# Longer peeled prologue for the pipelined attention loop, with job tables for projections, transposes and sums rescheduled across all engines

A Trainium2 kernel in raw Bass, reviewed for correctness before it was run.

## The reference

~~~python
import numpy as np
import jax
import jax.numpy as jnp
def _softmax(x, axis=-1):
    return jax.nn.softmax(x, axis=axis)
def _gelu(x):
    return jax.nn.gelu(x, approximate=True)
def _silu(x):
    return jax.nn.silu(x)
def _sigmoid(x):
    return jax.nn.sigmoid(x)
def _layernorm(x, axis=-1, eps=1e-05):
    m = jnp.mean(x, axis=axis, keepdims=True)
    v = jnp.var(x, axis=axis, keepdims=True)
    return (x - m) / jnp.sqrt(v + eps)
def _scatter_add(tgt, idx, src, axis=0):
    return tgt.at[idx].add(src)
def _segment_sum(src, seg, n):
    return jax.ops.segment_sum(src, seg, n)
kernel_name = 'mk_macaron_d1_jaxref_r8_7b8f40'
def setup_inputs(seed: int=0):
    np.random.seed(seed)
    _w = jnp.asarray
    def _L0_attn_setup():
        import jax, jax.numpy as jnp
        import numpy as np
        B, N, D = (2, 256, 128)
        H, DH = (16, 64)
        SOFTCLAMP = 50.0
        SCALE = DH ** (-0.5)
        key = jax.random.key(seed)
        ks = jax.random.split(key, 5)
        std = D ** (-0.5)
        return {'x': jax.random.normal(ks[0], (B, N, D), dtype=jnp.float32), 'Wq': jax.random.normal(ks[1], (H * DH, D), dtype=jnp.float32) * std, 'Wk': jax.random.normal(ks[2], (H * DH, D), dtype=jnp.float32) * std, 'Wv': jax.random.normal(ks[3], (H * DH, D), dtype=jnp.float32) * std, 'Wo': jax.random.normal(ks[4], (D, H * DH), dtype=jnp.float32) * std}
    _L0_attn_in = _L0_attn_setup()
    def _L0_ffn_setup():
        import jax, jax.numpy as jnp
        import numpy as np
        EPS = 1e-08
        def _ternary_linear(x, w):
            alpha = jnp.mean(jnp.abs(w))
            w_t = jnp.sign(w) * (jnp.abs(w) > 0.5 * alpha).astype(w.dtype)
            w_q = w + jax.lax.stop_gradient(w_t - w)
            d = x.shape[-1]
            rms = jnp.sqrt(jnp.sum(x * x, axis=-1, keepdims=True)) / jnp.sqrt(jnp.asarray(d, x.dtype))
            x_norm = x / (rms + EPS)
            return jnp.einsum('bsd,fd->bsf', x_norm, w_q)
        key = jax.random.key(seed)
        k1, k2, k3 = jax.random.split(key, 3)
        d_model, d_ff = (128, 512)
        B, S = (4, 512)
        x = jax.random.normal(k1, (B, S, d_model), dtype=jnp.float32)
        w_up = jax.random.normal(k2, (d_ff, d_model), dtype=jnp.float32) * 0.02
        w_down = jax.random.normal(k3, (d_model, d_ff), dtype=jnp.float32) * 0.02
        return {'x': x, 'w_up': w_up, 'w_down': w_down}
    _L0_ffn_in = _L0_ffn_setup()
    _d = {'L0_attn_x': _L0_attn_in['x'], 'L0_attn_Wq': _L0_attn_in['Wq'], 'L0_attn_Wk': _L0_attn_in['Wk'], 'L0_attn_Wv': _L0_attn_in['Wv'], 'L0_attn_Wo': _L0_attn_in['Wo'], 'L0_ffn_w_up': _L0_ffn_in['w_up'], 'L0_ffn_w_down': _L0_ffn_in['w_down']}
    _x0 = _d['L0_attn_x']
    _d['L0_attn_x'] = jax.random.normal(jax.random.fold_in(jax.random.key(seed), 1), (1, 2048, 128), dtype=_x0.dtype)
    del _x0
    return _d
def reference(L0_attn_x, L0_attn_Wq, L0_attn_Wk, L0_attn_Wv, L0_attn_Wo, L0_ffn_w_up, L0_ffn_w_down):
    def _L0_attn_ref(x, Wq, Wk, Wv, Wo):
        import jax, jax.numpy as jnp
        import numpy as np
        B, N, D = (2, 256, 128)
        H, DH = (16, 64)
        SOFTCLAMP = 50.0
        SCALE = DH ** (-0.5)
        b, n, _ = x.shape
        q = jnp.einsum('bnd,fd->bnf', x, Wq).reshape(b, n, H, DH).transpose(0, 2, 1, 3)
        k = jnp.einsum('bnd,fd->bnf', x, Wk).reshape(b, n, H, DH).transpose(0, 2, 1, 3)
        v = jnp.einsum('bnd,fd->bnf', x, Wv).reshape(b, n, H, DH).transpose(0, 2, 1, 3)
        sim = jnp.einsum('bhid,bhjd->bhij', q, k) * SCALE
        sim = SOFTCLAMP * jnp.tanh(sim / SOFTCLAMP)
        causal = jnp.tril(jnp.ones((n, n), dtype=bool))
        sim = jnp.where(causal, sim, jnp.finfo(sim.dtype).min)
        attn = jax.nn.softmax(sim, axis=-1)
        out = jnp.einsum('bhij,bhjd->bhid', attn, v)
        out = out.transpose(0, 2, 1, 3).reshape(b, n, H * DH)
        return jnp.einsum('bnf,df->bnd', out, Wo)
    def _L0_ffn_ref(x, w_up, w_down):
        import jax, jax.numpy as jnp
        import numpy as np
        EPS = 1e-08
        def _ternary_linear(x, w):
            alpha = jnp.mean(jnp.abs(w))
            w_t = jnp.sign(w) * (jnp.abs(w) > 0.5 * alpha).astype(w.dtype)
            w_q = w + jax.lax.stop_gradient(w_t - w)
            d = x.shape[-1]
            rms = jnp.sqrt(jnp.sum(x * x, axis=-1, keepdims=True)) / jnp.sqrt(jnp.asarray(d, x.dtype))
            x_norm = x / (rms + EPS)
            return jnp.einsum('bsd,fd->bsf', x_norm, w_q)
        h = jax.nn.gelu(_ternary_linear(x, w_up), approximate=False)
        return _ternary_linear(h, w_down)
    x = L0_attn_x
    x = x + 0.5 * _L0_ffn_ref(_layernorm(x, axis=-1), L0_ffn_w_up, L0_ffn_w_down)
    x = x + _L0_attn_ref(_layernorm(x, axis=-1), L0_attn_Wq, L0_attn_Wk, L0_attn_Wv, L0_attn_Wo)
    x = x + 0.5 * _L0_ffn_ref(_layernorm(x, axis=-1), L0_ffn_w_up, L0_ffn_w_down)
    return x
_drawn_inputs = setup_inputs
def setup_inputs(seed=0):
    import zlib
    import numpy as np
    out = dict(_drawn_inputs(seed))
    spreads = {}
    factors = {}
    for name, (base, spread) in spreads.items():
        noise = np.random.default_rng([zlib.crc32(name.encode()), seed]).standard_normal(out[name].shape)
        drawn = base * np.exp(spread * noise) if base else spread * noise
        out[name] = jnp.asarray(drawn.astype(out[name].dtype))
    for name, factor in factors.items():
        out[name] = (out[name] * factor).astype(out[name].dtype)
    return out
~~~

## The kernel before

This version passed the check below.

~~~python
from contextlib import ExitStack
import concourse.bass as bass
from concourse import mybir
ALU = mybir.AluOpType
ACT = mybir.ActivationFunctionType
F32 = mybir.dt.float32
F32R = mybir.dt.float32r
P = 128
CH = 512
TPC = CH // P
LEAD = 4
AHEAD = 2
PBUF = 5
ROT = 6
def causal_units(chunks):
    units = []
    for c in reversed(range(chunks)):
        units += [(c, TPC * c + k, P * k) for k in range(TPC)]
        units += [(c, jt, 0) for jt in reversed(range(TPC * c))]
    return units
def bass_macaron_block(nc: bass.Bass, x, wq, wk, wv, wo, w_up, w_down, out):
    _, N, D = x.shape
    F = w_up.shape[0]
    HDH = wq.shape[0]
    DH = 64
    PAIRS = HDH // P
    TILES = N // P
    CHUNKS = N // CH
    FT = F // P
    LN_EPS, RMS_EPS = 1e-5, 1e-8
    SOFTCLAMP = 50.0
    SCALE = DH ** -0.5
    assert D == P and N % CH == 0 and HDH % P == 0 and P == 2 * DH and F % P == 0 and CHUNKS == 4
    UNITS_OF = causal_units(CHUNKS)
    UNITS = len(UNITS_OF)
    first_unit = {c: min(u for u, x_ in enumerate(UNITS_OF) if x_[0] == c) for c in range(CHUNKS)}
    last_unit = {c: max(u for u, x_ in enumerate(UNITS_OF) if x_[0] == c) for c in range(CHUNKS)}
    rank = {c: CHUNKS - 1 - c for c in range(CHUNKS)}
    diag_rank = {}
    for u, (c, jt, _) in enumerate(UNITS_OF):
        if jt >= TPC * c:
            diag_rank[u] = len(diag_rank) + 1
    DIAGS = len(diag_rank)
    POOL_SUMS = (7, 9, 12, 14, 20, 22, 24, 26, 32, 34)
    JOBS = [
        (8, "WT", 0, 1), (10, "WoT", 0, 0), (12, "K", 3, 1), (14, "V", 3, 1), (16, "Q", 3, 1), (18, "den", 3, 0),
        (20, "K", 2, 1), (22, "out", 3, 0), (23, "V", 2, 1), (26, "Q", 2, 1), (30, "den", 2, 0), (31, "K", 1, 1),
        (33, "out", 2, 0), (34, "V", 1, 1), (35, "Q", 1, 1), (38, "den", 1, 0), (40, "K", 0, 1), (41, "out", 1, 0),
        (42, "den", 0, 0), (43, "V", 0, 1), (44, "Q", 0, 1), (45, "out", 0, 0),
    ]
    FIRST_JOBS = [(-1, "xa", 3, 0), (-1, "WT", 0, 0), (-1, "xa", 2, 0), (-1, "K", 3, 0), (-1, "Q", 3, 0),
                  (-1, "xa", 1, 0), (-1, "V", 3, 0), (-1, "K", 2, 0), (-1, "xa", 0, 0),
                  (0, "V", 2, 0), (1, "K", 1, 0), (2, "Q", 2, 0), (3, "V", 1, 0), (4, "Q", 1, 0), (4, "K", 0, 0),
                  (5, "V", 0, 0), (5, "Q", 0, 0)]
    LAST_JOBS = [(10, "WoT", 0, 0), (18, "den", 3, 0), (22, "out", 3, 0), (26, "fin", 3, 0), (30, "den", 2, 0),
                 (33, "out", 2, 0), (36, "fin", 2, 0), (38, "den", 1, 0), (UNITS, "out", 1, 0), (UNITS, "den", 0, 0),
                 (UNITS, "fin", 1, 0), (UNITS, "out", 0, 0), (UNITS, "fin", 0, 0)]
    ORDER = list(reversed(range(CHUNKS)))
    CHAIN = {"K": 1, "Q": 1, "WT": 1, "den": 3}
    NJ, NFJ = len(JOBS), len(FIRST_JOBS)
    NC = sum(CHAIN.get(j[1], 0) for j in JOBS)
    NFC = sum(CHAIN.get(j[1], 0) for j in FIRST_JOBS)
    assert NJ % 2 == 0 and len(JOBS) == len(LAST_JOBS) + 9 and JOBS == sorted(JOBS, key=lambda j: j[0])
    with ExitStack() as ctx:
        def sb(name, shape, dt=F32):
            return ctx.enter_context(nc.sbuf_tensor(name, shape, dt))
        def sem(name):
            return ctx.enter_context(nc.semaphore(name))
        psum = ctx.enter_context(nc.psum_tensor("psum", [P, 8, CH], F32))
        ident = sb("ident", [P, P])
        ones = sb("ones", [P, P])
        causal = sb("causal", [P, 2, P])
        X = sb("X", [P, TILES, D])
        w_up_nat = sb("w_up_nat", [P, FT, D])
        w_dn_nat = sb("w_dn_nat", [P, F])
        tern_neg = sb("tern_neg", [P, F])
        w_up_t = sb("w_up_t", [P, F], F32R)
        w_dn_t = sb("w_dn_t", [P, FT, D], F32R)
        abs_sum = sb("abs_sum", [P, 2])
        thr = sb("thr", [P, 4])
        stats = sb("stats", [P, TILES, 6])
        mv = sb("mv", [P, TILES, 2])
        root_in = sb("root_in", [P, 2, TILES])
        root_out = sb("root_out", [P, 2, TILES])
        small = sb("small", [P, TILES])
        scale_t = sb("scale_t", [P, TILES])
        shift_t = sb("shift_t", [P, TILES])
        xn = sb("xn", [P, 4, TPC, D])
        xaT = sb("xaT", [P, N])
        yT = sb("yT", [P, N])
        Qs = sb("Qs", [P, 2, N], F32R)
        K1 = sb("K1", [P, 2, N], F32R)
        K2 = sb("K2", [P, 2, N], F32R)
        V = sb("V", [P, TILES, P])
        clamped = sb("clamped", [P, 2, 2, CH])
        probs = sb("probs", [P, PBUF, 2, CH])
        psums = sb("psums", [P, 2, 2, CH])
        den_t = sb("den_t", [P, CH])
        den_r = sb("den_r", [P, CH // 32])
        den_b = sb("den_b", [P, CH])
        rden = sb("rden", [P, CH])
        OT = sb("OT", [P, 2, CH])
        raw_qkv = sb("raw_qkv", [P, 3, D])
        raw_o = sb("raw_o", [P, P])
        WTh = sb("WTh", [P, 2, P], F32R)
        WTl = sb("WTl", [P, 2, P], F32R)
        WvT = sb("WvT", [P, P])
        xah = sb("xah", [P, N], F32R)
        xal = sb("xal", [P, N], F32R)
        WoT = sb("WoT", [P, D])
        xh = K1[:, 0, 0:2 * CH].rearrange("p (b n) -> p b n", b=2)
        xl = K1[:, 1, 0:2 * CH].rearrange("p (b n) -> p b n", b=2)
        hh, hl = ([T[:, part, :].rearrange("p (f n) -> p f n", f=FT) for T in (Qs, K2)] for part in range(2))
        h = probs[:, 0:4, :, :].rearrange("p a b n -> p (a b) n").rearrange("p (b f) n -> p b f n", b=2)
        hsq = [clamped[:, :, :, :].rearrange("p a b n -> p (a b) n"), psums[:, :, :, :].rearrange("p a b n -> p (a b) n")]
        consts_ready = sem("consts_ready")
        x_loaded = [sem(f"x_loaded{c}") for c in range(CHUNKS)]
        ffn_w_loaded = sem("ffn_w_loaded")
        vstep = sem("vstep")
        gstep = sem("gstep")
        abs_summed = sem("abs_summed")
        thr_summed = sem("thr_summed")
        tern_ready = sem("tern_ready")
        tern_turned = sem("tern_turned")
        tern_stored = sem("tern_stored")
        root_asked = sem("root_asked")
        root_done = sem("root_done")
        xn_ready = sem("xn_ready")
        xn_turned = sem("xn_turned")
        xh_ready = sem("xh_ready")
        xl_ready = sem("xl_ready")
        up_done = sem("up_done")
        gelu_done = sem("gelu_done")
        sq_done = sem("sq_done")
        h_split = sem("h_split")
        down_done = sem("down_done")
        ss_done = sem("ss_done")
        yT_stored = sem("yT_stored")
        y_turned = sem("y_turned")
        x_updated = sem("x_updated")
        yT_cleared = sem("yT_cleared")
        scale_ready = sem("scale_ready")
        xa_ready = sem("xa_ready")
        xah_stored = sem("xah_stored")
        xaT_stored = sem("xaT_stored")
        raw_loaded = sem("raw_loaded")
        raw_o_loaded = sem("raw_o_loaded")
        side_done = sem("side_done")
        side_taken = sem("side_taken")
        vchain = sem("vchain")
        k_swapped = sem("k_swapped")
        scored = sem("scored")
        clamp_done = sem("clamp_done")
        exp_done = sem("exp_done")
        masked = sem("masked")
        summed = sem("summed")
        pv_done = sem("pv_done")
        normed = sem("normed")
        out_stored = sem("out_stored")
        x_v = x[0].rearrange("(t p) d -> p t d", p=P)
        out_v = out[0].rearrange("(t p) d -> p t d", p=P)
        wqkv_rows = [w.rearrange("(a p) d -> a p d", p=P) for w in (wq, wk, wv)]
        wo_cols = wo.rearrange("d (a f) -> a d f", f=P)
        def S(slot):
            return psum[:, 2 * slot:2 * slot + 2, :]
        def O(q):
            return psum[:, 4 + q % 2, :]
        def side(i, first=False):
            return psum[:, 6 + (i if first else i + NFJ) % 2, :]
        Y_BANK, SS_BANK = psum[:, 6, :], psum[:, 7, :]
        block = ctx.enter_context(nc.Block())
        @block.sync
        def _(sp):
            for c in range(CHUNKS):
                sp.dma_start(X[:, TPC * c:TPC * (c + 1), :], x_v[:, TPC * c:TPC * (c + 1), :]).then_inc(x_loaded[c], 16)
            def load_qkv(pair):
                for i, w in enumerate(wqkv_rows):
                    sp.dma_start(raw_qkv[:, i, :], w[pair]).then_inc(raw_loaded, 16)
            def swap_k(pair, c, taken):
                sp.wait_ge(side_taken, taken)
                sp.wait_ge(k_swapped, (pair * CHUNKS + rank[c]) * 32)
                cols = slice(CH * c, CH * (c + 1))
                sp.dma_start(K2[DH:P, :, cols].bitcast(F32), K1[0:DH, :, cols].bitcast(F32)).then_inc(k_swapped, 16)
                sp.dma_start(K2[0:DH, :, cols].bitcast(F32), K1[DH:P, :, cols].bitcast(F32)).then_inc(k_swapped, 16)
            load_qkv(0)
            sp.dma_start(raw_o[:, :], wo_cols[0]).then_inc(raw_o_loaded, 16)
            for i, (_, kind, c, _) in enumerate(FIRST_JOBS):
                if kind == "K":
                    swap_k(0, c, i + 1)
            with sp.Fori(0, PAIRS - 1) as p:
                load_qkv(p + 1)
                for i, (_, kind, c, nxt) in enumerate(JOBS):
                    if kind == "K":
                        swap_k(p + 1, c, p * NJ + NFJ + i + 1)
                    if kind == "WoT":
                        sp.wait_ge(side_taken, p * NJ + NFJ + i + 1)
                        sp.dma_start(raw_o[:, :], wo_cols[p + 1]).then_inc(raw_o_loaded, 16)
            for r, c in enumerate(ORDER):
                sp.wait_ge(x_updated, CHUNKS + 1 + r)
                sp.dma_start(out_v[:, TPC * c:TPC * (c + 1), :], X[:, TPC * c:TPC * (c + 1), :]).then_inc(out_stored, 16)
            sp.wait_ge(out_stored, 16 * CHUNKS)
        @block.tensor
        def _(pe):
            pe.wait_ge(consts_ready, 3)
            pe.wait_ge(abs_summed, 4)
            pe.matmul(SS_BANK[:, 0:2], ones[:, :], abs_sum[:, :], start=True, stop=True).then_inc(thr_summed, 1)
            pe.wait_ge(tern_ready, 2)
            for f in range(FT):
                pe.transpose(psum[:, 0, P * f:P * (f + 1)], w_up_nat[:, f, :], ident[:, :])
            for f in range(FT):
                last = pe.transpose(psum[:, 1, P * f:P * (f + 1)], w_dn_nat[:, P * f:P * (f + 1)], ident[:, :])
            last.then_inc(tern_turned, 1)
            pe.wait_ge(tern_stored, 2)
            def turn_xn(n, free):
                pe.wait_ge(xn_ready, n + 1)
                if free is not None:
                    pe.wait_ge(*free)
                for t in range(TPC):
                    last = pe.transpose(psum[:, n % 2, P * t:P * (t + 1)], xn[:, n % 2, t, :], ident[:, :])
                last.then_inc(xn_turned, 1)
            def ffn(k):
                b = CHUNKS * k
                def turn(c):
                    n = b + c
                    turn_xn(n, (xl_ready, b + c - 1) if c >= 2 else None)
                turn(0)
                for c in range(CHUNKS):
                    if c + 1 < CHUNKS:
                        turn(c + 1)
                    pe.wait_ge(xl_ready, b + c + 1)
                    pe.wait_ge(xh_ready, b + c + 1)
                    for f in range(FT):
                        if c > 0:
                            pe.wait_ge(gelu_done, FT * (b + c - 1) + f + 1)
                        bank = psum[:, 2 + f, :]
                        w = w_up_t[:, P * f:P * (f + 1)]
                        pe.matmul(bank, w, xh[:, c % 2, :], start=True, stop=False)
                        pe.matmul(bank, w, xl[:, c % 2, :], start=False, stop=True).then_inc(up_done, 1)
                    if c > 0:
                        down(b, c - 1)
                    if c > 1:
                        sum_h(b, c - 2)
                down(b, CHUNKS - 1)
                sum_h(b, CHUNKS - 2)
                sum_h(b, CHUNKS - 1)
                for r in range(CHUNKS):
                    turn_y(b, r)
            def down(b, c):
                if c > 0:
                    pe.wait_ge(yT_stored, b + c)
                for f in range(FT):
                    pe.wait_ge(h_split, FT * (b + c) + f + 1)
                    w = w_dn_t[:, f, :]
                    pe.matmul(Y_BANK, w, hh[c % 2][:, f, :], start=(f == 0), stop=False)
                    last = pe.matmul(Y_BANK, w, hl[c % 2][:, f, :], start=False, stop=(f == FT - 1))
                last.then_inc(down_done, 1)
            def sum_h(b, c):
                pe.wait_ge(gstep, 3 * (b + c + 1))
                for t in range(TPC):
                    i = TPC * c + t
                    last = pe.matmul(SS_BANK[:, i:i + 1], hsq[c % 2][:, 0, P * t:P * (t + 1)], ones[:, 0:1],
                                     start=True, stop=True)
                last.then_inc(ss_done, 1)
            def turn_y(b, r):
                c = ORDER[r]
                pe.wait_ge(yT_stored, b + c + 1)
                if r >= 2:
                    pe.wait_ge(x_updated, b + r - 1)
                turn_tokens(psum[:, r % 2, :], c).then_inc(y_turned, 1)
            def turn_tokens(bank, c):
                for t in range(TPC):
                    last = pe.transpose(bank[:, P * t:P * (t + 1)],
                                        yT[:, CH * c + P * t:CH * c + P * (t + 1)], ident[:, :])
                return last
            ffn(0)
            def job(i_in, base, entry, pair, first=False):
                _, kind, c, _ = entry
                bank = side(i_in, first)
                cols = slice(CH * c, CH * (c + 1))
                if not first:
                    pe.wait_ge(side_taken, base + i_in - 1)
                elif i_in > 1:
                    pe.wait_ge(side_taken, i_in - 1)
                if kind in "KQ":
                    w = slice("QK".index(kind), "QK".index(kind) + 1)
                    pe.matmul(bank, WTh[:, w, :], xah[:, cols], start=True, stop=False)
                    pe.matmul(bank, WTh[:, w, :], xal[:, cols], start=False, stop=False)
                    last = pe.matmul(bank, WTl[:, w, :], xah[:, cols], start=False, stop=True)
                elif kind == "V":
                    for t in range(TPC):
                        a = CH * c + P * t
                        last = pe.matmul(bank[:, P * t:P * (t + 1)], xaT[:, a:a + P], WvT[:, :],
                                         start=True, stop=True)
                elif kind == "WT":
                    pe.wait_ge(raw_loaded, (pair + 1) * 48)
                    for i in range(3):
                        last = pe.transpose(bank[:, P * i:P * (i + 1)], raw_qkv[:, i, :], ident[:, :])
                elif kind == "WoT":
                    pe.wait_ge(raw_o_loaded, (pair + 1) * 16)
                    last = pe.transpose(bank[:, 0:P], raw_o[:, :], ident[:, :])
                elif kind == "xa":
                    pe.wait_ge(xa_ready, rank[c] + 1)
                    for t in range(TPC):
                        last = pe.transpose(bank[:, P * t:P * (t + 1)], xn[:, rank[c], t, :], ident[:, :])
                elif kind == "fin":
                    out_i = next(i for i, e in enumerate(LAST_JOBS) if e[1:3] == ("out", c))
                    pe.wait_ge(side_taken, base + out_i + 1)
                    last = turn_tokens(bank, c)
                elif kind == "den":
                    pe.wait_ge(summed, pair * UNITS + last_unit[c] + 1)
                    for a in range(2):
                        last = pe.matmul(bank[DH * a:DH * (a + 1), :], ones[:, 0:DH], psums[:, rank[c] % 2, a, :],
                                         start=True, stop=True)
                elif kind == "out":
                    pe.wait_ge(normed, pair * CHUNKS + rank[c] + 1)
                    last = pe.matmul(bank, WoT[:, :], OT[:, rank[c] % 2, :], start=True, stop=True)
                last.then_inc(side_done, 1)
            def first_use(jt, c):
                return jt % TPC == (0 if jt >= TPC * c else TPC - 1)
            def score(pair, u, need=None, fresh=False):
                c, jt, off = UNITS_OF[u]
                slot = u % 2
                if not (fresh and u < 2):
                    pe.wait_ge(clamp_done, pair * UNITS + u - 1)
                if need is not None:
                    pe.wait_ge(side_taken, need)
                if c == CHUNKS - 1 and first_use(jt, c):
                    pe.wait_ge(k_swapped, (pair * CHUNKS + rank[jt // TPC] + 1) * 32)
                for a in range(2):
                    o = S(slot)[:, a, off:CH]
                    q = Qs[:, a, CH * c + off:CH * (c + 1)]
                    pe.matmul(o, K1[:, a, P * jt:P * (jt + 1)], q, start=True, stop=False)
                    last = pe.matmul(o, K2[:, a, P * jt:P * (jt + 1)], q, start=False, stop=True)
                last.then_inc(scored, 1)
            def attend(pair, u, need=None, fresh=False):
                c, jt, off = UNITS_OF[u]
                first, last_one = u == first_unit[c], u == last_unit[c]
                if u in diag_rank:
                    pe.wait_ge(masked, pair * DIAGS + diag_rank[u])
                else:
                    pe.wait_ge(exp_done, pair * UNITS + u + 1)
                if first and not fresh and rank[c] != 1:
                    pe.wait_ge(normed, pair * CHUNKS + rank[c] - 1)
                if need is not None:
                    pe.wait_ge(side_taken, need)
                for a in range(2):
                    o = O(rank[c])[DH * a:DH * (a + 1), off:CH]
                    last = pe.matmul(o, V[:, jt, DH * a:DH * (a + 1)], probs[:, u % PBUF, a, off:CH],
                                     start=first, stop=last_one)
                last.then_inc(pv_done, 1)
            def two_slots(pair, s, jobs, base):
                now = [(i, e) for i, e in enumerate(jobs) if e[0] in (s, s + 1)]
                for i, e in now:
                    if e[1] == "den":
                        job(i, base, e, pair)
                for u in (s + LEAD, s + LEAD + 1):
                    if u < UNITS:
                        score(pair, u)
                    elif jobs is not LAST_JOBS:
                        score(pair + 1, u - UNITS)
                for i, e in now:
                    if e[1] != "den":
                        job(i, base, e, pair + 1 if e[3] else pair)
                for v in (s, s + 1):
                    attend(pair + v // UNITS, v % UNITS)
            def first_two_slots(s):
                def after(kind, c):
                    return 1 + next(i for i, e in enumerate(FIRST_JOBS) if e[1:3] == (kind, c))
                for u in (s + LEAD, s + LEAD + 1):
                    k_chunk = {0: 3, TPC: 2, 2 * TPC: 1}.get(u)
                    score(0, u, k_chunk and after("K", k_chunk), True)
                for i, e in enumerate(FIRST_JOBS):
                    if e[0] in (s, s + 1):
                        job(i, 0, e, 0, first=True)
                for v in (s, s + 1):
                    v_chunk = {0: 3, TPC: 2}.get(v)
                    attend(0, v, v_chunk and after("V", v_chunk), True)
            for i, e in enumerate(FIRST_JOBS):
                if e[0] < 0:
                    job(i, 0, e, 0, first=True)
            for u in range(LEAD):
                score(0, u, 5 if u == 0 else None, fresh=True)
            for s in range(0, ROT, 2):
                first_two_slots(s)
            with pe.Fori(0, PAIRS - 1) as p:
                for s in range(ROT, ROT + UNITS, 2):
                    two_slots(p, s, JOBS, p * NJ + NFJ)
            for s in range(ROT, UNITS, 2):
                two_slots(PAIRS - 1, s, LAST_JOBS, (PAIRS - 1) * NJ + NFJ)
            for i, e in enumerate(LAST_JOBS):
                if e[0] >= UNITS:
                    job(i, (PAIRS - 1) * NJ + NFJ, e, PAIRS - 1)
            ffn(1)
        @block.scalar
        def _(act):
            def roots(n):
                act.wait_ge(root_asked, n + 1)
                act.activation(root_out[:, :, :], root_in[:, :, :], ACT.Sqrt).then_inc(root_done, 1)
            def high_part(b, c):
                act.wait_ge(xn_turned, b + c + 1)
                if c >= 2:
                    act.wait_ge(up_done, FT * (b + c - 1))
                act.copy(xh[:, c % 2, :], psum[:, c % 2, :]).then_inc(xh_ready, 1)
            def ffn(k):
                b = CHUNKS * k
                high_part(b, 0)
                for c in range(CHUNKS):
                    if c + 1 < CHUNKS:
                        high_part(b, c + 1)
                    for f in range(FT):
                        act.wait_ge(up_done, FT * (b + c) + f + 1)
                        if c >= 2:
                            act.wait_ge(h_split, FT * (b + c - 2) + f + 1)
                            act.wait_ge(sq_done, FT * (b + c - 2) + f + 1)
                        act.activation(h[:, c % 2, f, :], psum[:, 2 + f, :], ACT.Gelu).then_inc(gelu_done, 1)
                    if c > 0:
                        store_y(b, c - 1)
                    for f in range(FT):
                        act.wait_ge(gelu_done, FT * (b + c) + f + 1)
                        if c >= 2 and f == 0:
                            act.wait_ge(ss_done, b + c - 1)
                        o = hsq[c % 2][:, f, :]
                        act.activation(o, h[:, c % 2, f, :], ACT.Square).then_inc(sq_done, 1)
                store_y(b, CHUNKS - 1)
            def store_y(b, c):
                act.wait_ge(down_done, b + c + 1)
                act.copy(yT[:, CH * c:CH * (c + 1)], Y_BANK).then_inc(yT_stored, 1)
            act.dma_start(w_up_nat[:, :, :], w_up.rearrange("(t p) d -> p t d", p=P)).then_inc(ffn_w_loaded, 16)
            act.dma_start(w_dn_nat[:, :], w_down).then_inc(ffn_w_loaded, 16)
            roots(0)
            ffn(0)
            roots(1)
            roots(2)
            def normalise_xa(r):
                act.wait_ge(scale_ready, 1)
                for t in range(TPC):
                    i = TPC * ORDER[r] + t
                    ins = act.activation(xn[:, r, t, :], X[:, i, :], ACT.Identity, bias=shift_t[:, i:i + 1],
                                         scale=scale_t[:, i:i + 1])
                ins.then_inc(xa_ready, 1)
            def store_xa(r):
                i = next(i for i, e in enumerate(FIRST_JOBS) if e[1:3] == ("xa", ORDER[r]))
                cols = slice(CH * ORDER[r], CH * (ORDER[r] + 1))
                act.wait_ge(side_done, i + 1)
                act.copy(xah[:, cols], side(i, True)).then_inc(xah_stored, 1)
                act.copy(xaT[:, cols], side(i, True)).then_inc(xaT_stored, 1)
            normalise_xa(0)
            normalise_xa(1)
            store_xa(0)
            normalise_xa(2)
            store_xa(1)
            normalise_xa(3)
            store_xa(2)
            store_xa(3)
            def clamp(pair, u, fresh=False):
                c, jt, off = UNITS_OF[u]
                act.wait_ge(scored, pair * UNITS + u + 1)
                if not (fresh and u < 2):
                    act.wait_ge(exp_done, pair * UNITS + u - 1)
                act.activation(clamped[:, u % 2, :, off:CH], S(u % 2)[:, :, off:CH], ACT.Tanh,
                               scale=SCALE / SOFTCLAMP).then_inc(clamp_done, 1)
            def exps(pair, u, fresh=False):
                c, jt, off = UNITS_OF[u]
                act.wait_ge(clamp_done, pair * UNITS + u + 1)
                if not (fresh and u < PBUF):
                    act.wait_ge(pv_done, pair * UNITS + u + 1 - PBUF)
                    act.wait_ge(summed, pair * UNITS + u + 1 - PBUF)
                act.activation(probs[:, u % PBUF, :, off:CH], clamped[:, u % 2, :, off:CH], ACT.Exp,
                               scale=SOFTCLAMP).then_inc(exp_done, 1)
            def slot(pair, s, fresh=False, last=False):
                if s + 1 < UNITS:
                    clamp(pair, s + 1, fresh)
                elif not last:
                    clamp(pair + 1, s + 1 - UNITS)
                exps(pair + s // UNITS, s % UNITS, fresh)
            clamp(0, 0, True)
            for s in range(ROT):
                slot(0, s, True)
            with act.Fori(0, PAIRS - 1) as p:
                for s in range(ROT, ROT + UNITS):
                    slot(p, s)
            for s in range(ROT, UNITS):
                slot(PAIRS - 1, s, last=True)
            roots(3)
            ffn(1)
            roots(4)
        @block.gpsimd
        def _(pool):
            pool.memset(ones[:, :], 1.0).then_inc(consts_ready, 1)
            pool.memset(ident[:, :], 0.0).then_inc(consts_ready, 1)
            pool.wait_ge(consts_ready, 2)
            pool.affine_select(out=ident[:, :], in_=ident[:, :], pattern=[[-1, P]], compare_op=ALU.not_equal,
                               fill=1.0, base=0, channel_multiplier=1).then_inc(consts_ready, 1)
            pool.memset(causal[:, :, :], 1.0).then_inc(consts_ready, 1)
            pool.wait_ge(consts_ready, 4)
            pool.affine_select(out=causal[:, :, :], in_=causal[:, :, :], pattern=[[0, 2], [1, P]],
                               compare_op=ALU.is_ge, fill=0.0, base=0, channel_multiplier=-1).then_inc(consts_ready, 1)
            pool.wait_ge(consts_ready, 5)
            def sum_squares(k):
                for c in range(CHUNKS):
                    n = CHUNKS * k + c
                    sq = hsq[c % 2]
                    pool.wait_ge(sq_done, FT * (n + 1))
                    pool.tensor_tensor(sq[:, 0, :], sq[:, 0, :], sq[:, 1, :], ALU.add).then_inc(gstep, 1)
                    pool.tensor_tensor(sq[:, 2, :], sq[:, 2, :], sq[:, 3, :], ALU.add).then_inc(gstep, 1)
                    pool.wait_ge(gstep, 3 * n + 2)
                    pool.tensor_tensor(sq[:, 0, :], sq[:, 0, :], sq[:, 2, :], ALU.add).then_inc(gstep, 1)
            def mask(pair, u):
                c, jt, off = UNITS_OF[u]
                pool.wait_ge(exp_done, pair * UNITS + u + 1)
                tile = probs[:, u % PBUF, :, off:off + P]
                pool.tensor_tensor(tile, tile, causal[:, :, :], ALU.mult).then_inc(masked, 1)
            def add_probs(pair, u):
                c = UNITS_OF[u][0]
                pool.wait_ge(exp_done, pair * UNITS + u + 1)
                pool.wait_ge(summed, pair * UNITS + u)
                total = psums[:, rank[c] % 2, :, :]
                pool.tensor_tensor(total, total, probs[:, u % PBUF, :, :], ALU.add).then_inc(summed, 1)
            sum_squares(0)
            for s in range(TPC):
                mask(0, s)
            with pool.Fori(0, PAIRS - 1) as p:
                for s in range(ROT, ROT + UNITS):
                    if s % UNITS in diag_rank:
                        mask(p + s // UNITS, s % UNITS)
                    if s in POOL_SUMS:
                        add_probs(p, s)
            for s in range(ROT, UNITS):
                if s in diag_rank:
                    mask(PAIRS - 1, s)
                if s in POOL_SUMS:
                    add_probs(PAIRS - 1, s)
            sum_squares(1)
        @block.vector
        def _(dve):
            steps = [0]
            def step(ins):
                steps[0] += 1
                ins.then_inc(vstep, 1)
                dve.wait_ge(vstep, steps[0])
            def ternary():
                dve.wait_ge(ffn_w_loaded, 32)
                w_up_flat = w_up_nat[:, :, :].rearrange("p t d -> p (t d)")
                for i, w in enumerate((w_up_flat, w_dn_nat[:, :])):
                    dve.scalar_tensor_tensor(tern_neg[:, :], w, -1.0, w, ALU.mult, ALU.max).then_inc(abs_summed, 1)
                    dve.wait_ge(abs_summed, 2 * i + 1)
                    dve.tensor_reduce(abs_sum[:, i:i + 1], tern_neg[:, :], mybir.AxisListType.X,
                                      ALU.add).then_inc(abs_summed, 1)
                    dve.wait_ge(abs_summed, 2 * i + 2)
                dve.wait_ge(thr_summed, 1)
                dve.tensor_scalar(thr[:, 0:2], SS_BANK[:, 0:2], 0.5 / (F * D), None, ALU.mult)
                step(dve.tensor_scalar(thr[:, 2:4], SS_BANK[:, 0:2], -0.5 / (F * D), None, ALU.mult))
                for i, w in enumerate((w_up_flat, w_dn_nat[:, :])):
                    step(dve.tensor_scalar(tern_neg[:, :], w, thr[:, 2 + i:3 + i], None, ALU.is_lt))
                    dve.scalar_tensor_tensor(w, w, thr[:, i:i + 1], tern_neg[:, :], ALU.is_gt,
                                             ALU.subtract).then_inc(tern_ready, 1)
                    dve.wait_ge(tern_ready, i + 1)
                dve.wait_ge(tern_turned, 1)
                dve.tensor_copy(w_up_t[:, :], psum[:, 0, :]).then_inc(tern_stored, 1)
                dve.tensor_copy(w_dn_t[:, :, :].rearrange("p t d -> p (t d)"), psum[:, 1, :]).then_inc(tern_stored, 1)
                dve.memset(yT[:, :], 0.0).then_inc(yT_cleared, 1)
            def statistics(c):
                for t in range(TPC * c, TPC * (c + 1)):
                    ins = dve.bn_stats(stats[:, t, :], X[:, t, :])
                step(ins)
                for t in range(TPC * c, TPC * (c + 1)):
                    ins = dve.bn_aggr(mv[:, t, :], stats[:, t, :])
                step(ins)
            def norm_scale(n, with_rms):
                step(dve.tensor_scalar(root_in[:, 0, :], mv[:, :, 1], LN_EPS, None, ALU.add))
                if with_rms:
                    step(dve.reciprocal(small[:, :], root_in[:, 0, :]))
                    ins = dve.tensor_tensor(root_in[:, 1, :], small[:, :], mv[:, :, 1], ALU.mult)
                else:
                    ins = dve.tensor_copy(root_in[:, 1, :], root_in[:, 0, :])
                ins.then_inc(root_asked, 1)
                if n == 0:
                    ternary()
                dve.wait_ge(root_done, n + 1)
                if with_rms:
                    step(dve.scalar_tensor_tensor(small[:, :], root_out[:, 1, :], RMS_EPS, root_out[:, 0, :],
                                                  ALU.add, ALU.mult))
                    step(dve.reciprocal(scale_t[:, :], small[:, :]))
                else:
                    step(dve.reciprocal(scale_t[:, :], root_out[:, 0, :]))
            def normalise(n, c):
                if n >= 2:
                    dve.wait_ge(xn_turned, n - 1)
                for t in range(TPC):
                    i = TPC * c + t
                    ins = dve.tensor_scalar(xn[:, n % 2, t, :], X[:, i, :], mv[:, i, 0:1], scale_t[:, i:i + 1],
                                            ALU.subtract, ALU.mult)
                ins.then_inc(xn_ready, 1)
            def low_part(b, c):
                dve.wait_ge(xh_ready, b + c + 1)
                if c >= 2:
                    dve.wait_ge(up_done, FT * (b + c - 1))
                dve.tensor_tensor(xl[:, c % 2, :], psum[:, c % 2, :], xh[:, c % 2, :].bitcast(F32),
                                  ALU.subtract).then_inc(xl_ready, 1)
            def ffn(k, n_root):
                b = CHUNKS * k
                normalise(b, 0)
                normalise(b + 1, 1)
                low_part(b, 0)
                for c in range(CHUNKS):
                    if c + 1 < CHUNKS:
                        low_part(b, c + 1)
                    if c + 2 < CHUNKS:
                        normalise(b + c + 2, c + 2)
                    if c > 0:
                        dve.wait_ge(down_done, b + c)
                    for f in range(FT):
                        dve.wait_ge(gelu_done, FT * (b + c) + f + 1)
                        step(dve.tensor_copy(hh[c % 2][:, f, :], h[:, c % 2, f, :]))
                        dve.tensor_tensor(hl[c % 2][:, f, :], h[:, c % 2, f, :], hh[c % 2][:, f, :].bitcast(F32),
                                          ALU.subtract).then_inc(h_split, 1)
                dve.wait_ge(ss_done, b + CHUNKS)
                dve.tensor_scalar(root_in[:, 0, :], SS_BANK[:, 0:TILES], 1.0 / F, None,
                                  ALU.mult).then_inc(root_asked, 1)
                dve.wait_ge(root_done, n_root + 1)
                step(dve.tensor_scalar(small[:, :], root_out[:, 0, :], RMS_EPS, 2.0, ALU.add, ALU.mult))
                step(dve.reciprocal(scale_t[:, :], small[:, :]))
                for r, c in enumerate(ORDER):
                    dve.wait_ge(y_turned, b + r + 1)
                    for t in range(TPC):
                        i = TPC * c + t
                        ins = dve.scalar_tensor_tensor(X[:, i, :], psum[:, r % 2, P * t:P * (t + 1)],
                                                       scale_t[:, i:i + 1], X[:, i, :], ALU.mult, ALU.add)
                    ins.then_inc(x_updated, 1)
                    if k == 0:
                        dve.wait_ge(x_updated, r + 1)
                        statistics(c)
            for c in range(CHUNKS):
                dve.wait_ge(x_loaded[c], 16)
                statistics(c)
            norm_scale(0, True)
            ffn(0, 1)
            norm_scale(2, False)
            dve.wait_ge(vstep, steps[0])
            dve.scalar_tensor_tensor(shift_t[:, :], mv[:, :, 0], -1.0, scale_t[:, :], ALU.mult,
                                     ALU.mult).then_inc(scale_ready, 1)
            dve.memset(yT[:, :], 0.0).then_inc(yT_cleared, 1)
            def split(bank, c, T, chain):
                cols = slice(CH * c, CH * (c + 1))
                lo, hi = slice(0, DH), slice(DH, P)
                dve.tensor_copy(T[lo, 0, cols], bank[lo, :])
                dve.tensor_copy(T[hi, 1, cols], bank[hi, :]).then_inc(vchain, 1)
                dve.wait_ge(vchain, chain + 1)
                dve.tensor_tensor(T[hi, 0, cols], bank[lo, :], T[lo, 0, cols].bitcast(F32), ALU.subtract)
                return dve.tensor_tensor(T[lo, 1, cols], bank[hi, :], T[hi, 1, cols].bitcast(F32), ALU.subtract)
            def last_use(pair, units):
                return (pair - 1) * UNITS + units
            def take(i, base, entry, pair, chain, first=False):
                _, kind, c, _ = entry
                bank = side(i, first)
                cols = slice(CH * c, CH * (c + 1))
                dve.wait_ge(side_done, base + i + 1)
                if kind == "K":
                    if not first:
                        dve.wait_ge(scored, last_use(pair, first_unit[c] + TPC))
                    split(bank, c, K1, chain).then_inc(side_taken, 1)
                elif kind == "Q":
                    if not first:
                        dve.wait_ge(scored, last_use(pair, last_unit[c] + 1))
                    split(bank, c, Qs, chain).then_inc(side_taken, 1)
                elif kind == "V":
                    if not first:
                        dve.wait_ge(pv_done, last_use(pair, first_unit[c] + TPC))
                    dve.tensor_copy(V[:, TPC * c:TPC * (c + 1), :].rearrange("p t f -> p (t f)"),
                                    bank).then_inc(side_taken, 1)
                elif kind == "WT":
                    qk = bank[:, 0:2 * P].rearrange("p (i f) -> p i f", i=2)
                    dve.tensor_copy(WTh[:, :, :], qk).then_inc(vchain, 1)
                    dve.tensor_copy(WvT[:, :], bank[:, 2 * P:3 * P])
                    dve.wait_ge(vchain, chain + 1)
                    dve.tensor_tensor(WTl[:, :, :], qk, WTh[:, :, :].bitcast(F32), ALU.subtract).then_inc(side_taken, 1)
                elif kind == "xa":
                    dve.wait_ge(xah_stored, rank[c] + 1)
                    dve.wait_ge(xaT_stored, rank[c] + 1)
                    dve.tensor_tensor(xal[:, cols], bank, xah[:, cols].bitcast(F32), ALU.subtract).then_inc(side_taken, 1)
                elif kind == "fin":
                    x_c = X[:, TPC * c:TPC * (c + 1), :].rearrange("p t d -> p (t d)")
                    dve.tensor_tensor(x_c, bank, x_c, ALU.add).then_inc(side_taken, 1)
                    dve.wait_ge(side_taken, base + i + 1)
                    statistics(c)
                elif kind == "WoT":
                    dve.tensor_copy(WoT[:, :], bank[:, 0:P]).then_inc(side_taken, 1)
                elif kind == "den":
                    dve.transpose(den_t[:, :], bank).then_inc(side_taken, 1)
                    dve.wait_ge(side_taken, base + i + 1)
                    own = den_t[:, :].rearrange("p (b k) -> p b k", k=32)
                    dve.reciprocal(den_r[:, :], own[:, :, 0]).then_inc(vchain, 1)
                    dve.wait_ge(vchain, chain + 1)
                    dve.tensor_copy(den_b[:, :].rearrange("p (b k) -> p b k", k=32),
                                    den_r[:, :].unsqueeze(2).broadcast_to([P, CH // 32, 32])).then_inc(vchain, 1)
                    dve.wait_ge(vchain, chain + 2)
                    dve.transpose(rden[:, :], den_b[:, :]).then_inc(vchain, 1)
                    dve.wait_ge(vchain, chain + 3)
                    dve.wait_ge(pv_done, pair * UNITS + last_unit[c] + 1)
                    dve.tensor_tensor(OT[:, rank[c] % 2, :], O(rank[c]), rden[:, :], ALU.mult).then_inc(normed, 1)
                elif kind == "out":
                    dve.tensor_tensor(yT[:, cols], bank, yT[:, cols], ALU.add).then_inc(side_taken, 1)
            def add_probs(pair, u):
                c, jt, off = UNITS_OF[u]
                if u in POOL_SUMS:
                    return
                if u in diag_rank:
                    dve.wait_ge(masked, pair * DIAGS + diag_rank[u])
                else:
                    dve.wait_ge(exp_done, pair * UNITS + u + 1)
                dve.wait_ge(summed, pair * UNITS + u)
                total = psums[:, rank[c] % 2, :, off:CH]
                new = probs[:, u % PBUF, :, off:CH]
                if u == first_unit[c]:
                    dve.tensor_copy(total, new).then_inc(summed, 1)
                else:
                    dve.tensor_tensor(total, total, new, ALU.add).then_inc(summed, 1)
            def chain_before(jobs, i):
                return sum(CHAIN.get(e[1], 0) for e in jobs[:i])
            def slot(pair, s, jobs, base, chain):
                for i, e in enumerate(jobs):
                    if e[0] == s:
                        take(i, base, e, pair + 1 if e[3] else pair, chain + chain_before(jobs, i))
                u = s + AHEAD
                if u < UNITS:
                    add_probs(pair, u)
                elif jobs is not LAST_JOBS:
                    add_probs(pair + 1, u - UNITS)
            for s in range(-1, ROT):
                for i, e in enumerate(FIRST_JOBS):
                    if e[0] == s:
                        take(i, 0, e, 0, chain_before(FIRST_JOBS, i), first=True)
                if s == -1:
                    for u in range(AHEAD):
                        add_probs(0, u)
                else:
                    add_probs(0, s + AHEAD)
            with dve.Fori(0, PAIRS - 1) as p:
                for s in range(ROT, ROT + UNITS):
                    slot(p, s, JOBS, p * NJ + NFJ, p * NC + NFC)
            for s in range(ROT, UNITS + ROT):
                slot(PAIRS - 1, s, LAST_JOBS, (PAIRS - 1) * NJ + NFJ, (PAIRS - 1) * NC + NFC)
            norm_scale(3, True)
            ffn(1, 4)
_INS = ["L0_attn_x", "L0_attn_Wq", "L0_attn_Wk", "L0_attn_Wv", "L0_attn_Wo", "L0_ffn_w_up", "L0_ffn_w_down"]
def kernel(**inputs):
    import numpy as _np
    import concourse.bacc as _bacc
    from concourse import mybir as _mybir
    from concourse.bass_utils import run_bass_kernel_spmd as _run
    nc = _bacc.Bacc("TRN2", target_bir_lowering=False, num_devices=1)
    arrays, args = {}, []
    for name in _INS:
        a = _np.ascontiguousarray(inputs[name])
        arrays[f"in_{name}_dram"] = a
        args.append(nc.dram_tensor(f"in_{name}_dram", a.shape, _mybir.dt.from_np(a.dtype), kind="ExternalInput").ap())
    shape = tuple(inputs["L0_attn_x"].shape)
    args.append(nc.dram_tensor("out_0_dram", shape, _mybir.dt.float32, kind="ExternalOutput").ap())
    bass_macaron_block(nc, *args)
    r = _run(nc, [arrays], core_ids=[0])
    return r.results[0]["out_0_dram"]
~~~

## The change

The rotation point of the software-pipelined attention loop moves from slot 6 to slot 14, so the first pair's projections can spread over fourteen peeled slots instead of delaying the first scores. The last two chunks of normalised input are now stored, and the last one also produced, between attention slots on the scalar engine. The steady-state job table is re-timed to suit, and the pool engine uses one slot routine for prologue, loop and tail. In the prologue, the score and attend waits are derived from the job list rather than hand-picked.

~~~diff
--- before.py
+++ after.py
@@ -10,9 +10,9 @@
 TPC = CH // P
 LEAD = 4
 AHEAD = 2
 PBUF = 5
-ROT = 6
+ROT = 14
 def causal_units(chunks):
     units = []
     for c in reversed(range(chunks)):
         units += [(c, TPC * c + k, P * k) for k in range(TPC)]
@@ -42,18 +42,17 @@
             diag_rank[u] = len(diag_rank) + 1
     DIAGS = len(diag_rank)
     POOL_SUMS = (7, 9, 12, 14, 20, 22, 24, 26, 32, 34)
     JOBS = [
-        (8, "WT", 0, 1), (10, "WoT", 0, 0), (12, "K", 3, 1), (14, "V", 3, 1), (16, "Q", 3, 1), (18, "den", 3, 0),
-        (20, "K", 2, 1), (22, "out", 3, 0), (23, "V", 2, 1), (26, "Q", 2, 1), (30, "den", 2, 0), (31, "K", 1, 1),
-        (33, "out", 2, 0), (34, "V", 1, 1), (35, "Q", 1, 1), (38, "den", 1, 0), (40, "K", 0, 1), (41, "out", 1, 0),
-        (42, "den", 0, 0), (43, "V", 0, 1), (44, "Q", 0, 1), (45, "out", 0, 0),
+        (14, "WT", 0, 1), (15, "WoT", 0, 0), (16, "K", 3, 1), (18, "den", 3, 0), (19, "V", 3, 1), (21, "out", 3, 0),
+        (22, "Q", 3, 1), (24, "K", 2, 1), (26, "V", 2, 1), (30, "den", 2, 0), (31, "K", 1, 1), (33, "out", 2, 0),
+        (34, "V", 1, 1), (35, "Q", 2, 1), (37, "Q", 1, 1), (38, "den", 1, 0), (40, "K", 0, 1), (42, "den", 0, 0),
+        (43, "out", 1, 0), (45, "V", 0, 1), (46, "out", 0, 0), (50, "Q", 0, 1),
     ]
     FIRST_JOBS = [(-1, "xa", 3, 0), (-1, "WT", 0, 0), (-1, "xa", 2, 0), (-1, "K", 3, 0), (-1, "Q", 3, 0),
-                  (-1, "xa", 1, 0), (-1, "V", 3, 0), (-1, "K", 2, 0), (-1, "xa", 0, 0),
-                  (0, "V", 2, 0), (1, "K", 1, 0), (2, "Q", 2, 0), (3, "V", 1, 0), (4, "Q", 1, 0), (4, "K", 0, 0),
-                  (5, "V", 0, 0), (5, "Q", 0, 0)]
-    LAST_JOBS = [(10, "WoT", 0, 0), (18, "den", 3, 0), (22, "out", 3, 0), (26, "fin", 3, 0), (30, "den", 2, 0),
+                  (-1, "V", 3, 0), (-1, "K", 2, 0), (1, "xa", 1, 0), (2, "V", 2, 0), (3, "K", 1, 0), (4, "xa", 0, 0),
+                  (6, "V", 1, 0), (7, "K", 0, 0), (9, "Q", 2, 0), (10, "V", 0, 0), (12, "Q", 1, 0), (13, "Q", 0, 0)]
+    LAST_JOBS = [(15, "WoT", 0, 0), (18, "den", 3, 0), (21, "out", 3, 0), (24, "fin", 3, 0), (30, "den", 2, 0),
                  (33, "out", 2, 0), (36, "fin", 2, 0), (38, "den", 1, 0), (UNITS, "out", 1, 0), (UNITS, "den", 0, 0),
                  (UNITS, "fin", 1, 0), (UNITS, "out", 0, 0), (UNITS, "fin", 0, 0)]
     ORDER = list(reversed(range(CHUNKS)))
     CHAIN = {"K": 1, "Q": 1, "WT": 1, "den": 3}
@@ -363,24 +362,25 @@
                         job(i, base, e, pair + 1 if e[3] else pair)
                 for v in (s, s + 1):
                     attend(pair + v // UNITS, v % UNITS)
             def first_two_slots(s):
-                def after(kind, c):
-                    return 1 + next(i for i, e in enumerate(FIRST_JOBS) if e[1:3] == (kind, c))
                 for u in (s + LEAD, s + LEAD + 1):
-                    k_chunk = {0: 3, TPC: 2, 2 * TPC: 1}.get(u)
-                    score(0, u, k_chunk and after("K", k_chunk), True)
+                    score(0, u, score_needs(u), True)
                 for i, e in enumerate(FIRST_JOBS):
                     if e[0] in (s, s + 1):
                         job(i, 0, e, 0, first=True)
                 for v in (s, s + 1):
-                    v_chunk = {0: 3, TPC: 2}.get(v)
-                    attend(0, v, v_chunk and after("V", v_chunk), True)
+                    attend(0, v, after("V", UNITS_OF[v][1] // TPC), True)
+            def after(kind, c):
+                return 1 + next(i for i, e in enumerate(FIRST_JOBS) if e[1:3] == (kind, c))
+            def score_needs(u):
+                c, jt, _ = UNITS_OF[u]
+                return max(after("K", jt // TPC), after("Q", c))
             for i, e in enumerate(FIRST_JOBS):
                 if e[0] < 0:
                     job(i, 0, e, 0, first=True)
             for u in range(LEAD):
-                score(0, u, 5 if u == 0 else None, fresh=True)
+                score(0, u, score_needs(u), fresh=True)
             for s in range(0, ROT, 2):
                 first_two_slots(s)
             with pe.Fori(0, PAIRS - 1) as p:
                 for s in range(ROT, ROT + UNITS, 2):
@@ -448,11 +448,8 @@
             normalise_xa(1)
             store_xa(0)
             normalise_xa(2)
             store_xa(1)
-            normalise_xa(3)
-            store_xa(2)
-            store_xa(3)
             def clamp(pair, u, fresh=False):
                 c, jt, off = UNITS_OF[u]
                 act.wait_ge(scored, pair * UNITS + u + 1)
                 if not (fresh and u < 2):
@@ -475,8 +472,14 @@
                 exps(pair + s // UNITS, s % UNITS, fresh)
             clamp(0, 0, True)
             for s in range(ROT):
                 slot(0, s, True)
+                if s == 0:
+                    normalise_xa(3)
+                elif s == 2:
+                    store_xa(2)
+                elif s == 6:
+                    store_xa(3)
             with act.Fori(0, PAIRS - 1) as p:
                 for s in range(ROT, ROT + UNITS):
                     slot(p, s)
             for s in range(ROT, UNITS):
@@ -516,21 +519,20 @@
                 pool.wait_ge(summed, pair * UNITS + u)
                 total = psums[:, rank[c] % 2, :, :]
                 pool.tensor_tensor(total, total, probs[:, u % PBUF, :, :], ALU.add).then_inc(summed, 1)
             sum_squares(0)
-            for s in range(TPC):
-                mask(0, s)
+            def slot(pair, u):
+                if u in diag_rank:
+                    mask(pair, u)
+                if u in POOL_SUMS:
+                    add_probs(pair, u)
+            for s in range(ROT):
+                slot(0, s)
             with pool.Fori(0, PAIRS - 1) as p:
                 for s in range(ROT, ROT + UNITS):
-                    if s % UNITS in diag_rank:
-                        mask(p + s // UNITS, s % UNITS)
-                    if s in POOL_SUMS:
-                        add_probs(p, s)
+                    slot(p + s // UNITS, s % UNITS)
             for s in range(ROT, UNITS):
-                if s in diag_rank:
-                    mask(PAIRS - 1, s)
-                if s in POOL_SUMS:
-                    add_probs(PAIRS - 1, s)
+                slot(PAIRS - 1, s)
             sum_squares(1)
         @block.vector
         def _(dve):
             steps = [0]
~~~

## The check

The check is the build for the chip, then a run in the instruction-level simulator with its race detector on. The run must end, and the outputs must be finite and agree with the reference within bounds. The ways it can end:

A. it passes
B. a data race: two accesses to the same memory (SBUF, PSUM or DRAM) that nothing orders, a PSUM bank conflict among them
C. a semaphore race: a wait that different increments can meet, or an increment or clear that is not ordered with a wait and can change what the wait sees
D. deadlock or hang: instructions wait on each other for ever, whether the build finds the cycle, the simulator stops, or the run times out
E. NaN or inf turns up in an output or on the way
F. wrong values: finite, but they differ from the reference by more than the check allows
G. a read of memory that was never written or still holds another tile's data, or an access out of bounds
H. the build refuses the kernel: no space, an operand or instruction that the hardware rules do not allow, or a check of the builder such as low-precision accumulation
I. the chip stops the program with an error

## The review, before the run

Fixed numbers: 40 units. Chunk 3 is units 0–15, chunk 2 is 16–27, chunk 1 is 28–35, chunk 0 is 36–39. NFJ = 17, NJ = 22, NC = 21, NFC = 9. The asserts hold: 22 = 13 + 9, the slots are sorted, and NJ is even, so side-bank parity survives the loop. ROT is even, so the two-slot windows tile 0–13, 14–53 and 14–39.

**Prologue deadlock (least trusted place).** The scalar engine now blocks on PE jobs between attention slots.
- `store_xa(2)` follows slot 2 and waits for `side_done` 8. PE issues job 7 (`xa` 1) after score 5. Score 5 needs `clamp_done` 4, and `clamp(0, 3)` runs inside slot 2.
- `store_xa(3)` follows slot 6 and waits for `side_done` 11. Job 10 follows score 9, which needs `clamp_done` 8, and clamp 7 runs inside slot 6. Exp 6 there needs only `pv_done` 2 and `summed` 2.
- Score 8 needs `side_taken` 10. DVE takes K1 at slot 3 after adding unit 4, whose exp needs no `pv_done`.
- Score 17 needs clamp 15, the first clamp of ACT's loop. Loops are per engine, and waits across that edge already existed.
- `normalise_xa(3)` runs after slot 0, before job 10 needs `xa_ready` 4.

One slot earlier for either store would hang. As placed, both complete.

**First projections.** A job waits `side_taken >= i_in - 1`, so job i sees jobs up to i-2 taken. K3 (3) sees WT (1), K1 (9) sees `xa` 1 (7), and K0 (12) sees `xa` 0 (10). The V jobs come later than their `xa`. `xa` takes wait on both ACT stores, so a side bank is not rewritten under ACT.

**Prologue scores and attends.** `score_needs` gives 5 for units 0–3, 7 for 4–7, 10 for 8–11, 13 for 12–15 and 14 for 16–17. Attends need 6, 9, 12 and 15. Every such job is in an earlier window, or before the scores. `k_swapped` is still awaited at units 0, 4, 8 and 12.

**Loop scores and attends without explicit needs.**
- Scores of the next pair start in window 36. Job 13 has by then waited for jobs 0–11, which cover Q3 (6) and K3 (2).
- Attend 12 in window 52 needs V0 (19). Job 21 in window 50 waits `base + 20`, so job 19 has been taken.
- Q2 (13) is covered before unit 16 is scored. Q0 (21) is covered by job 1 of the following trip (waits `base`), or by the first `den` in the tail; unit 36 is scored only in window 32.

**Overwrites of Q, K and V.** K waits for `scored` 4, 20, 32 and 40; Q for 16, 28, 36 and 40; V for `pv_done` 4, 20, 32 and 40. Each is reached before its slot. WTh is rewritten only after the next WT job's `side_done`, behind the last Q0 matmul.

**Den, OT and O banks.** In every window `den` has the lowest index, so issuing it first keeps job order, including 42/43. `psums` buffer 0 is reused at slot 38 after the `den` 1 take in that same slot. OT halves are reused only after the matching `out` is taken. The skipped wait for rank 1 is covered because the `out` 0 job (slot 46) waited for `normed` before the next trip's unit 16.

**Counts.** `summed` alternates by exact value between DVE and pool: pool owns 7, 9, 12, 14 and so on, each waiting for the exact previous count. The prologue covers 7, 9 and 12, and the loop covers 14 through next-pair 12 once each. DVE adds 0–15 in the prologue and 16–55 per trip. `vchain` is 9 and then 21 per trip. UNITS is divisible by PBUF.

**Sync engine.** Swap targets come from the table indices. `raw_qkv` and `raw_o` are reloaded only after the matching take.

**Memory and numerics.** `xn[:, 3]` has no alias. X chunk 0 is read long before `fin` writes it. Formulas, dtypes and accumulation flags are unchanged, and there are no new unwritten reads.

A 92%, B 2%, C 1%, D 3%, E 0.3%, F 1%, G 0.3%, H 0.3%, I 0.1%.

Forecast: A

## The result

The version passed the check.

## An earlier try

An earlier version of this change deadlocked:

~~~text
DeadlockException: Deadlock detected!
simulate(): machine quiescent with 7 timeline(s) still parked — deadlock:
  core 0 I-1791: parked on SemWait { wait: SyncWait { sync_type: semaphore, id: 135, ant_name: Some("side_done"), wait_mode: sem_ge_imm, wait_value: Some(11), wait_reg: None }, receive_overhead_ns: 8 }
  core 0 I-1792: parked on DeviceAcquire { device: Engine { engine: Activation, component: WAIT_STAGE }, role: OTHER, parts: DeviceParts { mask: 65535, mode: 0 } }
  core 0 I-1794: parked on DeviceAcquire { device: Engine { engine: Activation, component: WAIT_STAGE }, role: OTHER, parts: DeviceParts { mask: 65535, mode: 0 } }
  core 0 I-2566: parked on SemWait { wait: SyncWait { sync_type: semaphore, id: 141, ant_name: Some("exp_done"), wait_mode: sem_ge_imm, wait_value: Some(8), wait_reg: None }, receive_overhead_ns: 8 }
  core 0 I-3103: parked on SemWait { wait: SyncWait { sync_type: semaphore, id: 135, ant_name: Some("side_done"), wait_mode: sem_ge_imm, wait_value: Some(11), wait_reg: None }, receive_overhead_ns: 11 }
[cut]
~~~

From that version to this one:

~~~diff
--- before.py
+++ after.py
@@ -477,7 +477,7 @@
                     normalise_xa(3)
                 elif s == 2:
                     store_xa(2)
-                elif s == 5:
+                elif s == 6:
                     store_xa(3)
             with act.Fori(0, PAIRS - 1) as p:
                 for s in range(ROT, ROT + UNITS):
~~~

## Which parts matter

Each of these was run through the same check:

- the change without its part at lines 14 to 14 (from `ROT = 6`) of the kernel before: deadlocked ("DeadlockException: Deadlock detected! / simulate(): machine quiescent with 14 timeline(s) still parked — deadlock: /   core 0 I-1802: parked on SemWait { wait: SyncWait { sync_type: semaphore, id: 139, ant_name: Some("scored"), wait_mode: sem_ge_reg, wait_value: None, wait_reg: Some("Activation_tmp_1799") }, receive_overhead_ns: 4 }")
- the change without its part at lines 46 to 55 (from `(8, "WT", 0, 1), (10, "WoT", 0, 0), (12, "K", 3, 1), (14, "V", 3, 1), `) of the kernel before: deadlocked ("DeadlockException: Deadlock detected! / simulate(): machine quiescent with 22 timeline(s) still parked — deadlock: /   core 0 I-1725: parked on SemWait { wait: SyncWait { sync_type: semaphore, id: 139, ant_name: Some("scored"), wait_mode: sem_ge_imm, wait_value: Some(1), wait_reg: None }, receive_overhead_ns: 8 }")

## Why

The version passes. The riskiest change puts three pieces of scalar-engine work between attention slots, two of which wait for the tensor engine: `store_xa(2)` after slot 2 and `store_xa(3)` after slot 6. The tensor engine in turn waits for the scalar engine through `clamp_done`.

**`store_xa(3)`.**
- In the scalar program it stands after `slot(0, 6)`, which has run `clamp(0, 7)`, so `clamp_done` can reach 8 before it. It waits for `side_done` 11, the completion of job 10, `(4, "xa", 0, 0)`.
- In the tensor program that job stands after scores 8 and 9. Score 9 runs `pe.wait_ge(clamp_done, pair * UNITS + u - 1)` with the value 8. The value is available, so job 10 is issued.
- In the earlier try the store stood after slot 5, whose last clamp is unit 6, so `clamp_done` stopped at 7. Score 9 then waited for clamp 7, behind the store on the scalar engine, and the store waited for job 10, behind score 9 on the tensor engine.
- The log fits: two instructions are parked on `side_done` 11, which match the scalar store and the vector take of job 10. Two more instructions are parked on acquiring the Activation engine's wait stage. A wait for `exp_done` 8 matches pool's sum of unit 7. No tensor line is among those printed, so that half of the cycle is derived from the code.

**`store_xa(2)`.** It waits for `side_done` 8, that is job 7, which follows score 5. Score 5 needs `clamp_done` 4, and `clamp(0, 3)` runs inside slot 2. One slot earlier would close the same cycle (not run).

**The late side.**
- Until `store_xa(3)` runs, the vector engine holds at its take of job 10, with units 0 to 5 summed.
- The tensor engine holds at job 12, which waits for `side_taken` 11. It has then issued scores up to 11 and attends up to 5.
- Slot 10 can still complete, because exp 10 needs `pv_done` 6 and `summed` 6. Slot 11 cannot, because clamp 12 needs score 12. By this count the store may stand after any slot from 6 to 10; only 5 and 6 were run.

**Old tables with the new placement.** This run deadlocked with the scalar engine on `scored` 1.
- In the old table `xa` 1 is job 5 and `K` 2 is job 7, both before score 0.
- Job 7 waits for `side_taken` 6, so for the vector take of job 5. That take waits for `xah_stored` 3, from `store_xa(2)`.
- That store stands behind `clamp(0, 0, True)`, which waits for score 0. Moving the stores required moving the jobs.

**Old `ROT` with the new tables.** With `ROT = 6` neither the tensor nor the vector engine emits jobs 11 to 16, and `elif s == 6` is never reached. `K0` is job 12, so score 12 lacks its `k_swapped` 128 and clamp 12 lacks its score. That fits the printed `scored` wait with a register value; the rest of the chain is derived.

**Operands ready in the prologue.** `score_needs` takes the maximum of the K and Q jobs. It gives 13 for units 12 to 15 and 14 for units 16 and 17. In the loop the waits are indirect. Job 0 of the first trip waits for `side_taken` 16, which covers `Q1`, and job 1 waits for 17, which covers `Q0`. Both precede the scores of units 28 and 36.

**Pool.** `slot(p + s // UNITS, s % UNITS)` covers slots 47, 49 and 52, which are units 7, 9 and 12 of the next pair. The vector engine skips those units. Keeping the old test `if s in POOL_SUMS` would have left `summed` short (not run).

The evidence does not isolate the job-table retiming in the loop, `score_needs` or the pool routine.

## On a chip

The cycle argued above rests on program order and semaphore values in the code, not on timing, but no chip run is shown. The Trainium skill's page "ScalarE: Activation LUTs" says copy and identity appear in every table set, so the moved scalar work should not add a set switch of its own. The same page says the hardware functions are table approximations with error budgets; agreement within the bounds on a chip stays open, since no chip run is shown.

## The review in hindsight

The forecast was right. The deciding step was "Job 10 follows score 9, which needs `clamp_done` 8, and clamp 7 runs inside slot 6." It compares the store's place in the scalar program with the score's place in the tensor program, using exact values. The remark "One slot earlier for either store would hang" is borne out for `store_xa(3)` by the earlier try at slot 5. For `store_xa(2)` it agrees with the count but was not run.

One limit was left open: the review named a bound for the stores on the early side only, and on the late side checked just that slot 6 itself completes. The late side also has an edge, since by the same counting slot 11 could not complete before `store_xa(3)`, so the store after slot 11 would never be reached (not run). The version is inside both limits, so the forecast is unaffected.

## What to carry to other kernels

When blocking work is moved between the slots of a software pipeline, write down what each engine has already issued at that point and compare it with what the awaited job stands behind on the other engine. Here one slot separated a deadlock from a pass. When a peeled prologue changes length, treat the rotation constant, the job tables and the hand-placed work as one unit: leaving out the constant or the tables deadlocked.
